# A change to a kernel

A Trainium2 kernel in raw Bass. Each change is traced through the code before it is run; then its result is given, and at the end why.

## The inputs

From the reference program:

~~~python
kernel_name = 'mk_hybrid_d1_jaxref_r8_982b76'
~~~

The reference program's inputs, by name, type and shape:

~~~text
L0_attn_a_x: float32 [4, 512, 128]
L0_attn_a_Wq: float32 [128, 128]
L0_attn_a_bq: float32 [128]
L0_attn_a_Wk: float32 [128, 128]
L0_attn_a_bk: float32 [128]
L0_attn_a_Wv: float32 [128, 128]
L0_attn_a_bv: float32 [128]
L0_attn_a_Wo: float32 [128, 128]
L0_attn_a_bo: float32 [128]
L0_attn_b_norm_g: float32 [128]
L0_attn_b_norm_b: float32 [128]
L0_attn_b_Wconcept: float32 [128, 128]
L0_attn_b_bconcept: float32 [128]
L0_attn_b_Wcg: float32 [128, 128]
L0_attn_b_bcg: float32 [128]
L0_attn_b_Wfg: float32 [64, 128]
L0_attn_b_bfg: float32 [64]
L0_attn_b_Wtg: float32 [1, 128]
L0_attn_b_btg: float32 [1]
L0_attn_b_Wband: float32 [4, 128]
L0_attn_b_bband: float32 [4]
L0_attn_b_Wsp: float32 [128, 128]
L0_attn_b_freq_importance: float32 [64]
L0_attn_b_log_decay: float32 [64]
L0_attn_b_frequencies: float32 [64]
L0_attn_b_dt: float32 [64]
L0_attn_b_Wgate: float32 [128, 128]
L0_attn_b_bgate: float32 [128]
L0_attn_b_Wfs: float32 [128, 128]
L0_attn_b_output_scale: float32 [1]
L0_attn_b_norm2_g: float32 [128]
L0_attn_b_norm2_b: float32 [128]
L0_attn_b_W1: float32 [512, 128]
L0_attn_b_b1: float32 [512]
L0_attn_b_W2: float32 [128, 512]
L0_attn_b_b2: float32 [128]
L0_ffn_W1: float32 [8, 512, 128]
L0_ffn_W2: float32 [8, 128, 512]
L0_ffn_Wr: float32 [8, 128]
~~~

## The kernel

This version passes the check below. Parts that the changes do not touch are left out, as marked.

~~~python
import math
from contextlib import ExitStack
import concourse.bass as bass
import numpy as np
from concourse import mybir
ALU = mybir.AluOpType
ACT = mybir.ActivationFunctionType
AX = mybir.AxisListType
F32 = mybir.dt.float32
BF16 = mybir.dt.bfloat16
I32 = mybir.dt.int32
U32 = mybir.dt.uint32
P = 128
B, S, D = 4, 512, 128
NT = B * S // P
TPB = S // P
EPS = 1e-5
# ... lines 18 to 45 left out
    def __init__(self, engine, semaphore, base=0):
        self.engine, self.semaphore, self.count, self.base = engine, semaphore, 0, base
# ... lines 48 to 74 left out
def over_slot_tiles(engine, step, steps=NSLOT + 3, begin=0):
# ... lines 76 to 82 left out
class Router:
    def __init__(self, nc, ctx, c, mw, pads, xs_dram, s_weights):
# ... lines 85 to 88 left out
        self.mv = sb("mv", [P, NT, 2])
        self.std = sb("std", [P, NT])
        self.rstd = sb("rstd", [P, NT])
# ... lines 92 to 100 left out
        self.before = sb("before", [P, NT + 1, NE], BF16)
# ... lines 102 to 121 left out
    def begin(self, sem, x, bank_t, bank_r, bank_n):
# ... lines 123 to 127 left out
        self.s_mv = sem("router_moments")
        self.s_std = sem("router_std")
        self.s_number = sem("row_numbers")
        self.s_xn = sem("router_rows")
# ... lines 132 to 152 left out
    def moments(self, dve, g):
# ... lines 154 to 157 left out
        for t in range(g * GT, (g + 1) * GT):
            dve.bn_aggr(self.mv[:, t, :], self.stats[:, t, :]).then_inc(self.s_mv, 1)
    def normalize(self, dve, g):
        ts = slice(g * GT, (g + 1) * GT)
        dve.wait_ge(self.s_std, g + 1)
        self.chain.link(dve.reciprocal(self.rstd[:, ts], self.std[:, ts]))
        for t in range(g * GT, (g + 1) * GT):
            dve.tensor_scalar(self.rows[:, 0, t, 0:D], self.x[:, t, :], self.mv[:, t, 0:1], self.rstd[:, t:t + 1],
                              ALU.subtract, ALU.mult).then_inc(self.s_xn, 1)
# ... lines 167 to 222 left out
        ch.link(dve.tensor_tensor_scan(self.tiles_upto[:, :], c["one"][0:1, 0:NE], tiles[:, :], 0.0,
                                       ALU.mult, ALU.add))
# ... lines 225 to 246 left out
    def deviation(self, act, g):
        act.wait_ge(self.s_mv, (g + 1) * GT)
        act.activation(self.std[:, g * GT:(g + 1) * GT], self.mv[:, g * GT:(g + 1) * GT, 1], ACT.Sqrt,
# ... lines 250 to 258 left out
    def copy_rows(self, act, g):
        act.wait_ge(self.s_xn, (g + 1) * GT)
# ... lines 261 to 265 left out
    def transposes(self, pe, g):
        pe.wait_ge(self.s_xn, GT * g + GT)
# ... lines 268 to 312 left out
    def scatter(self, pool, g, k, tiles=range(GT)):
# ... lines 314 to 316 left out
        else:
            pool.wait_ge(self.s_xn, (g + 1) * GT)
# ... lines 319 to 506 left out
def attention(nc, ps, x, x_rows, c, consts, att, parts_dram, router, turns, experts, store, load_moe_weights, load_ssm_weights):
    with ExitStack() as ctx:
# ... lines 509 to 522 left out
        on = sb("on", [P, TPB, D])
        onT = w["wqk"]
        stats = sb("stats", [P, NT, 6])
        mv = sb("mv", [P, NT, 2])
        std = sb("std", [P, NT])
        rstd = sb("rstd", [P, NT])
# ... lines 529 to 539 left out
        s_eps, s_bf, s_one, s_ones = sem("eps_set"), sem("bf16_constants"), sem("one_rows_set"), sem("one_rows_in_hatk")
        s_chain = sem("dve_chain")
        s_mv, s_std, s_xn, s_t, s_xc = sem("moments"), sem("std"), sem("xn"), sem("xnT_psum"), sem("xnT_copied")
# ... lines 543 to 594 left out
        def _(pe):
            def transposed(b):
                pe.wait_ge(s_xn, TPB * (b + 1))
# ... lines 598 to 762 left out
        def _(dve):
            ch = Chain(dve, s_chain)
            def moments(b):
# ... lines 766 to 769 left out
                for t in range(b * TPB, (b + 1) * TPB):
                    dve.bn_aggr(mv[:, t, :], stats[:, t, :]).then_inc(s_mv, 1)
            def normalize(b):
                ts = slice(b * TPB, (b + 1) * TPB)
                dve.wait_ge(s_std, b + 1)
                ch.link(dve.reciprocal(rstd[:, ts], std[:, ts]))
                if b >= 2:
                    dve.wait_ge(s_t, b - 1)
                for t in range(TPB):
                    n = b * TPB + t
                    dve.tensor_scalar(xn[:, b % 2, t, :], x[:, n, :], mv[:, n, 0:1], rstd[:, n:n + 1],
                                      ALU.subtract, ALU.mult).then_inc(s_xn, 1)
# ... lines 782 to 868 left out
            dve.memset(c["eps"][:, :], EPS).then_inc(s_eps, 1)
# ... lines 870 to 950 left out
        def _(act):
# ... lines 952 to 954 left out
            def deviations(b):
                act.wait_ge(s_mv, (b + 1) * TPB)
                act.activation(std[:, b * TPB:(b + 1) * TPB], mv[:, b * TPB:(b + 1) * TPB, 1], ACT.Sqrt,
# ... lines 958 to 985 left out
            copy_xnT(0)
            deviations(1)
            copy_xnT(1)
            first_parts(0)
            deviations(2)
            second_parts(0)
            copy_xnT(2)
            store(0)
            first_parts(1)
            deviations(3)
            second_parts(1)
            copy_xnT(3)
            store(1)
            for b in (2, 3):
                first_parts(b)
                second_parts(b)
                store(b)
            turns.dt_gate(act)
            for b in (2, 3):
                act.wait_ge(s_store[b], 32)
            for u in range(UNITS):
                for k in range(5):
                    n = 5 * u + k
                    act.wait_ge(s_b, n + 1)
                    if k == 0 and u >= 2:
                        act.wait_ge(s_pv, u - 1)
                    act.activation(pt[:, u % 2, k, :], chunkB(n).rearrange("p a b -> p (a b)"), ACT.Exp).then_inc(s_e, 1)
                    if k == 4 and u:
                        o_copy(u - 1)
                    for part_, group in ROUTE_ACT.get((u, k), ()):
                        (router.deviation if part_ == "deviation" else router.copies)(act, group)
            def expert(i):
                experts.scalar(act, i, i % 4)
            router.deviation(act, 2)
            expert(0)
            o_copy(UNITS - 1)
            router.copy_T(act, 2)
            expert(1)
            expert(2)
            router.copy_rows(act, 2)
            expert(3)
            expert(4)
            expert(5)
            router.deviation(act, 3)
            expert(6)
            router.copy_T(act, 3)
            expert(7)
            expert(8)
            router.copy_rows(act, 3)
            over_slot_tiles(act, lambda i, u: experts.scalar(act, i, u), begin=9)
            router.gap_exponentials(act)
            turns.scalar_setup(act)
            act.wait_ge(router.s_gate, 1)
            experts.scale_first(act)
        @block.gpsimd
        def _(pool):
            def sums(b):
                for k in range(2):
                    pool.wait_ge(s_rot, 4 * b + 2 * k + 2)
                    if b >= 2:
                        pool.wait_ge(s_p0, 2 * (b - 2) + k + 1)
                        pool.wait_ge(s_r1, 2 * (b - 2) + k + 1)
                    pool.tensor_tensor(full[:, b % 2, k, :], rot[:, k, 0, :], rot[:, k, 1, :], ALU.add).then_inc(s_full, 1)
            def third_parts(b):
                if b >= 2:
                    pool.wait_ge(s_store[b - 2], 32)
                for k in range(2):
                    pool.wait_ge(s_p1, 2 * b + k + 1)
                    pool.wait_ge(s_r1, 2 * b + k + 1)
                    pool.tensor_tensor(part[:, b % 2, k, 2, :], rest[:, k, :], part[:, b % 2, k, 1, :],
                                       ALU.subtract).then_inc(s_p2, 1)
            pool.memset(c["one_rows"][:, :], 1.0).then_inc(s_one, 1)
            pool.memset(vext[:, :, :, :], 0.0).then_inc(s_fill, 1)
            pool.wait_ge(s_fill, 1)
            pool.memset(vext[:, :, :, DH:DH + 1], 1.0).then_inc(s_fill, 1)
            for b in range(B):
                sums(b)
                third_parts(b)
            pool.wait_ge(s_wo, 32)
            pool.wait_ge(s_xn, NT)
# ... lines 1066 to 1071 stand in the diff
                    pool.wait_ge(s_e, 5 * u + (4 if t < 2 else 5))
                    chunk, col = PLACE[0, t]
                    if t == 2:
                        own = pt[:, u % 2, chunk, :].rearrange("p (h q) -> p h q", h=HG)[:, :, 0:P]
                    else:
                        own = pt[:, u % 2, 0:HG, col:col + P]
                    pool.affine_select(out=own, in_=own, compare_op=ALU.is_ge, fill=0.0, base=0,
                                       pattern=[[0, HG], [1, P]], channel_multiplier=-1).then_inc(s_causal, 1)
                if u < turns.PARTS:
                    turns.angles(pool, u, angle_temp, bias_temp)
                if u == turns.PARTS:
                    pool.wait_ge(turns.s_made, 1)
                    router.numbers(pool)
                if u in SCATTERS:
                    router.scatter(pool, *SCATTERS[u])
            def expert(i):
                experts.results(pool, i, i % 4)
            expert(4)
            router.scatter(pool, 2, 0, range(0, 2))
            expert(5)
            router.scatter(pool, 2, 0, range(2, 4))
            expert(6)
            router.scatter(pool, 2, 1, range(0, 2))
            expert(7)
            router.scatter(pool, 2, 1, range(2, 4))
            for i in range(8, 12):
                expert(i)
            router.scatter(pool, 3, 0, range(0, 2))
            expert(12)
            router.scatter(pool, 3, 0, range(2, 4))
            expert(13)
            router.scatter(pool, 3, 1, range(0, 2))
            expert(14)
            router.scatter(pool, 3, 1, range(2, 4))
            over_slot_tiles(pool, lambda i, u: experts.results(pool, i, u), NSLOT + 4, begin=15)
            experts.add_first(pool)
        @block.sync
        def _(sp):
            def load_x(b):
                ts = slice(b * TPB, (b + 1) * TPB)
                sp.dma_start(x[:, ts, :], x_rows[:, ts, :]).then_inc(s_x[b], 16)
            def load_hats(u):
                b, g, slot = u // GROUPS, u % GROUPS, u % SLOTS
                of = lambda k, p: parts_dram[b, k, p].rearrange("(d h) t -> d h t", h=NH)[:, HG * g:HG * (g + 1), :]
                for i in range(3):
                    rows = slice(3 * i * DH, 3 * (i + 1) * DH)
                    sp.dma_start(hatq[rows, slot, :, :], bc(of(0, i), 3, 0)).then_inc(s_hat[slot], 16)
                    sp.dma_start(hatk[rows, slot, :, :],
                                 parts_dram[b, 1].rearrange("i (d h) t -> i d h t", h=NH)[:, :, HG * g:HG * (g + 1), :]
                                 ).then_inc(s_hat[slot], 16)
            def max_row(u):
                sp.wait_ge(s_mc, u + 1)
                sp.dma_start(hatq[MROW:KROWS, u % SLOTS, :, :], mT[:, :]).then_inc(s_md, 16)
            load_x(0)
            sp.dma_start(c["ident"][:, :], consts["ident"]).then_inc(s_ident, 16)
            for b in range(1, B):
                load_x(b)
            for k, v in consts.items():
                if k != "ident":
                    sp.dma_start(c[k][:, :], v).then_inc(s_const, 16)
            turns.load(sp)
            load_moe_weights(sp, -1)
            for k in ("wo", "bo"):
                sp.dma_start(w[k][:, :], att[k]).then_inc(s_wo, 16)
            sp.wait_ge(s_one, 1)
            sp.dma_start(hatk[MROW:KROWS, :, :, :].rearrange("p s h t -> p (s h) t"),
                         bc(c["one_rows"][:, :], SLOTS * HG, 1)).then_inc(s_ones, 16)
            for u in range(SLOTS):
                if u % GROUPS == 0:
                    sp.wait_ge(s_store[u // GROUPS], 32)
                load_hats(u)
            max_row(0)
            for u in range(UNITS):
                if u + 1 < UNITS:
                    max_row(u + 1)
                if u and u + SLOTS - 1 < UNITS:
                    n = u + SLOTS - 1
                    sp.wait_ge(s_store[n // GROUPS], 32)
                    sp.wait_ge(s_b, 5 * u)
                    load_hats(n)
# ... lines 1152 to 1185 left out
class Moments:
    def __init__(self, sb, sem, tag):
        self.stats = sb(f"{tag}_stats", [P, NT, 6])
        self.mv = sb(f"{tag}_mv", [P, NT, 2])
        self.std = sb(f"{tag}_std", [P, NT])
        self.rstd = sb(f"{tag}_rstd", [P, NT])
        self.s_st, self.s_mv, self.s_std = sem(f"{tag}_stats"), sem(f"{tag}_moments"), sem(f"{tag}_std")
        self.s_rstd, self.s_done = sem(f"{tag}_rstd"), sem(f"{tag}_normalized")
    def moments(self, dve, src, g):
# ... lines 1195 to 1197 left out
        for t in range(g * TPB, (g + 1) * TPB):
            dve.bn_aggr(self.mv[:, t, :], self.stats[:, t, :]).then_inc(self.s_mv, 1)
    def root(self, act, eps, g):
        ts = slice(g * TPB, (g + 1) * TPB)
        act.wait_ge(self.s_mv, (g + 1) * TPB)
        act.activation(self.std[:, ts], self.mv[:, ts, 1], ACT.Sqrt, bias=eps[:, 0:1]).then_inc(self.s_std, 1)
    def normalize(self, dve, dst, src, g):
        ts = slice(g * TPB, (g + 1) * TPB)
        dve.wait_ge(self.s_std, g + 1)
        dve.reciprocal(self.rstd[:, ts], self.std[:, ts]).then_inc(self.s_rstd, 1)
        dve.wait_ge(self.s_rstd, g + 1)
        for t in range(g * TPB, (g + 1) * TPB):
            dve.tensor_scalar(dst[:, t, :], src[:, t, :], self.mv[:, t, 0:1], self.rstd[:, t:t + 1],
# ... lines 1211 to 1314 left out
def ssm(nc, ps, x, c, w, weights_loaded, tables_loaded, router, turns):
    with ExitStack() as ctx:
# ... lines 1317 to 1327 left out
        mv = sb("mv", [P, NT, 2])
        std = sb("std", [P, 2, NT])
        rstd = sb("rstd", [P, 2, NT])
# ... lines 1331 to 1358 left out
        s_mv, s_std, s_rstd, s_xh = sem("moments"), sem("std"), sem("rstd"), sem("xh")
# ... lines 1360 to 1388 left out
        def _(dve):
            ch = Chain(dve, s_ch)
            def moments(b):
# ... lines 1392 to 1394 left out
                for t in range(b * TPB, (b + 1) * TPB):
                    dve.bn_aggr(mv[:, t, :], stats[:, t, :]).then_inc(s_mv, 1)
            def normalize(b):
                dve.wait_ge(s_std, 2 * (b + 1))
                dve.reciprocal(rstd[:, :, tiles(b)], std[:, :, tiles(b)]).then_inc(s_rstd, 1)
# ... lines 1400 to 1402 left out
                for t in range(TPB):
                    n = b * TPB + t
                    dve.tensor_scalar(xh[:, b % 2, t, :], x[:, n, :], mv[:, n, 0:1], rstd[:, 1, n:n + 1],
# ... lines 1406 to 1496 left out
            dve.memset(eps2[:, :], EPS * EPS).then_inc(s_set, 1)
# ... lines 1498 to 1588 left out
        def _(pool):
            def residual(b):
                pool.wait_ge(s_rstd, b + 1)
                for t in range(TPB):
                    n = b * TPB + t
                    pool.tensor_scalar(xi[:, n, :], x[:, n, :], mv[:, n, 0:1], rstd[:, 0, n:n + 1],
# ... lines 1595 to 1644 left out
        def _(act):
            act.wait_ge(s_set, 1)
            def roots(b):
                act.wait_ge(s_mv, TPB * (b + 1))
                var = mv[:, tiles(b), 1]
                act.activation(std[:, 0, tiles(b)], var, ACT.Sqrt, bias=c["eps"][:, 0:1]).then_inc(s_std, 1)
                act.activation(std[:, 1, tiles(b)], var, ACT.Sqrt, bias=eps2[:, 0:1], scale=1.0 + EPS).then_inc(s_std, 1)
# ... lines 1652 to 2091 left out
~~~

## The check

Each version is built for the chip and then run in the instruction-level simulator with its race detector on. The run must end, and the outputs must be finite and agree with the reference within bounds. A version can fail by a data race, a semaphore race, a deadlock, NaN or inf, wrong values, a read of memory that it has not written, or a refusal by the build. The simulator fills memory that was never written with NaN and refuses most reads of bytes that still belong to an earlier tile.

## Change 1, to the kernel above

~~~diff
--- before.py
+++ after.py
@@ -1066,6 +1066,9 @@
             for b in range(B):
                 xb = x[:, b * TPB:(b + 1) * TPB, :]
                 pool.tensor_tensor(xb, xb, bc(w["bo"][:, :], TPB, 1), ALU.add).then_inc(s_bo, 1)
+            pool.wait_ge(s_mv, NT)
+            pool.wait_ge(s_xn, NT)
+            pool.tensor_scalar(std[:, :], mv[:, :, 1], EPS, -0.5, ALU.add, ALU.pow).then_inc(s_one, 1)
             pool.wait_ge(s_const, 16 * (len(consts) - 1))
             for u in range(UNITS):
                 for t in range(TPB):
~~~

### Trace

1. One hunk, on the gpsimd queue of `attention`, between the `s_bo` loop and the `s_const` wait.
   - `pool.wait_ge(s_mv, NT)` waits on the moments semaphore.
   - `pool.wait_ge(s_xn, NT)` waits on the normalized-rows semaphore.
   - `pool.tensor_scalar(std[:, :], mv[:, :, 1], EPS, -0.5, ALU.add, ALU.pow).then_inc(s_one, 1)` reads `mv`, overwrites all of `std`, and adds one to `s_one`.

2. Can the two waits be met? NT = 4·512/128 = 16 and TPB = 4.
   - Each `bn_aggr(...).then_inc(s_mv, 1)` adds one per tile. Batch 0 brings `s_mv` to 4, batch 1 to 8, batch 3 to 16.
   - Each normalizing `tensor_scalar` adds one to `s_xn`, reaching 16 after batch 3.
   - The unchanged `pool.wait_ge(s_xn, NT)` stands just before the `s_bo` loop on the same queue, so the second wait is already satisfied there.
   - Reaching 16 on `s_xn` needs `s_std` = 4, which needs ACT's `act.wait_ge(s_mv, (b + 1) * TPB)` at 16, so the first is satisfied as well. No new dependency edge appears, hence no new cycle.

3. Is `mv` fully written before the Pool reads it? The read covers `mv[:, 0:16, 1]`, the variances. `bn_aggr` for t = 0..15 writes both columns, and its increments are attached to the writing instructions. `s_mv` = 16 covers all sixteen, so no unwritten bytes are read. ACT and DVE also read `mv`, but reads beside reads do not conflict.

4. Does the write of `std` race with ACT's writes or with DVE's reads?
   - ACT writes `std[:, b * TPB:(b + 1) * TPB]`. DVE waits `s_std >= b + 1` before `ch.link(dve.reciprocal(rstd[:, ts], std[:, ts]))`.
   - For b = 0 that is columns 0..3; for b = 3, columns 12..15 with `s_std` = 4.
   - The four row instructions for b = 3 follow that reciprocal on DVE and read its `rstd`. The body of `Chain.link` is not printed. Its use as the link between dependent DVE instructions, and the strict FIFO of VectorE, put the reciprocal's read before the sixteenth `s_xn` increment.
   - The new write starts after `s_xn` = 16. ACT's write is therefore ordered through `s_std` and `s_xn`, and DVE's read through `s_xn`.

5. Does something later read `std` and now get an inverse root? In the printed attention lines only `deviations` and `normalize` name it, and both are finished for all four batches by then. `Router`, `Moments` and `ssm` have their own `std`. The result is dead. DVE lines 782 to 868 are left out and are not guessed at.

6. Does the second increment of `s_one` upset a wait? The first is `pool.memset(c["one_rows"][:, :], 1.0).then_inc(s_one, 1)`, at the head of the same Pool queue. The printed wait is `sp.wait_ge(s_one, 1)`, before the load of `hatk[MROW:KROWS...]`.
   - If the new increment could arrive first, SP could read unset rows.
   - The Trainium skill's PSUM page calls the GpSimdE queue strict FIFO, while its GPSIMD page warns that each core starts the next instruction without a barrier. Yet an instruction signals only when all eight cores have done their shares, and each core does memset's share before the far later `tensor_scalar`. So the value 1 is memset's, and 2 comes later.
   - `wait_ge(..., 1)` stays true at 2. No printed line demands equality or a larger count on `s_one`.

7. Are operands legal? Output `[128, 16]` fp32, input `mv[:, :, 1]` is `[128, 16]` with an element step of 2, both allocated by `sb`, so in SBUF, which GpSimd may access. Two fp32 immediates serve as scalars. Dim 0 alone steps partitions. The Trainium skill does not say whether `ALU.pow` is accepted on GpSimd; no printed rule refuses it, which leaves a residual doubt about the build.

8. Can NaN or inf arise? A variance is not negative, and adding 1e-5 keeps the base positive; the power -0.5 is at most about 316. Finite.

9. Neighbours on Pool: the preceding `tensor_tensor` writes `x`, which shares no bytes with `mv` or `std`; the following `affine_select` touches `pt`. No Pool-to-Pool dependency through another core's partitions is added.

10. Weighing: no fault was found. The riskiest access is the overwrite of `std`, closed by `pool.wait_ge(s_xn, NT)`. The remaining risks are the unstated `pow` support on this engine and unseen users of `s_one` or `std`. The forecast is a pass, with a dead result that costs only Pool time.

Verdict before the run: it passes the check (chance of passing: 77 in 100).

### Result

The version was refused by the build.

~~~text
AssertionError: tensor_scalar on nc.gpsimd: op0=add and op1=pow must each be one of bypass, add, subtract, mult, max, min, is_equal, is_gt, is_ge, is_le, is_lt, the Pool engine's TENSOR_SCALAR op set (neuron-cc: NCC_IXCG966 "Instruction engine check failed (Pool)"; a bit-vector op pair is a Vector-engine-only form there, NCC_IBIR766). not_equal and the bit-vector ops run on nc.vector.tensor_scalar; divide, pow, mod and abs_max on neither engine's tensor_scalar
  line 2092, in kernel: whole(nc, x, out, pads, aps["c"], aps["att"], aps["ssm"], aps["moe"])
  line 2073, in whole: attention(nc, ps, x, x_rows, c, consts, att, parts, router, turns, experts, store, load_moe_weights, load_ssm_weights)
  line 1040, in attention: @block.gpsimd
  line 1071, in _: pool.tensor_scalar(std[:, :], mv[:, :, 1], EPS, -0.5, ALU.add, ALU.pow).then_inc(s_one, 1)
~~~

## Trying a fix

The message refuses line 1071, the added `pool.tensor_scalar(std[:, :], mv[:, :, 1], EPS, -0.5, ALU.add, ALU.pow)`: `op0=add` is in the Pool set, `op1=pow` is not. It also bars `pow` from the Vector engine's `tensor_scalar`, so a change of engine does not help. Step 7 only doubted this. A repair can leave the inverse root of variance plus `EPS` in `std` without `pow`. DVE's `reciprocal` already puts the inverse of ACT's `Sqrt` result into `rstd`; the bias of that `Sqrt` is on a left-out line, likely `c["eps"]`, set to `EPS`. A Pool copy of `rstd` keeps engine, destination, waits and the `s_one` increment. Recomputing on ACT and DVE would add handshakes for the same value. No other printed line uses `ALU.pow`.

~~~diff
--- before.py
+++ after.py
@@ -1069,5 +1069,5 @@
             pool.wait_ge(s_mv, NT)
             pool.wait_ge(s_xn, NT)
-            pool.tensor_scalar(std[:, :], mv[:, :, 1], EPS, -0.5, ALU.add, ALU.pow).then_inc(s_one, 1)
+            pool.tensor_copy(std[:, :], rstd[:, :]).then_inc(s_one, 1)
             pool.wait_ge(s_const, 16 * (len(consts) - 1))
             for u in range(UNITS):
~~~

A plain fp32 SBUF copy carries no ALU op to refuse. The new read of `rstd` follows all four reciprocals, since the sixteen `s_xn` increments come from instructions that use it; the overwrite of `std` follows ACT's writes and DVE's reads by the same wait. `s_one` still reaches 1 by the memset and 2 later on the same queue. The build refusal may have hidden a race on `std`, `rstd` or `s_one` through left-out lines, which weighs little. Chance of passing: 88 in 100.

The patched version passed the check.

The run confirms that, with the `pow` call gone, the version builds and passes the check; it was not run on a chip. The patch cures the fault for the check. It gives up the computation on Pool: `mv` is no longer read there, so the added `s_mv` wait guards no read. That `rstd` holds the same value rests on the left-out bias of `Sqrt`, marked likely, and no reader of `std` is printed after it.

## Why change 1 failed

The rule that decides is the one in the message, which the build enforces and for which it cites neuron-cc's NCC_IXCG966: `tensor_scalar` on `nc.gpsimd` accepts a fixed set of ALU ops, and both `op0` and `op1` must be in it. Before the change, the inverse root in `attention` came from a `Sqrt` activation followed by `dve.reciprocal`, so no such op was needed. Waits and semaphores play no part, because the build ends before anything runs.

On a chip. The build refuses this version, so no program exists and nothing reaches a chip.

The trace in hindsight. Step 7 went wrong. It came to the deciding op and wrote "no printed rule refuses it, which leaves a residual doubt about the build", then let the missing rule count toward a pass. What was left unchecked is whether `ALU.pow`, a name that exists in `ALU`, is accepted by `tensor_scalar` on `nc.gpsimd`.

The printed code gave a warning: the printed `tensor_scalar` calls whose ops can be read use `ALU.subtract` and `ALU.mult`, and inverse roots are split between ACT and DVE. That is a hint and not proof; the list itself is printed only in the message.

Step 10 named "unstated `pow` support" as a remaining risk yet ranked the overwrite of `std` as the riskiest access. The patched version keeps both waits, the write to `std` and the increment of `s_one`, and its pass agrees with steps 2, 4 and 6 for the check. It no longer reads `mv` on this line, so it does not test step 3. Step 10's "no fault was found" and its forecast of a pass fall with step 7.

To carry over. When a change adds a `tensor_scalar` on `nc.gpsimd`, check each of its two ops against that engine's set for that instruction form: `pow` is refused there, and moving the same call to `nc.vector` does not help.
